# A change to a kernel

A Trainium2 kernel in raw Bass. Each change is traced through the code before it is run; then its result is given, and at the end why.

## The inputs

From the reference program:

~~~python
kernel_name = 'mk_conv_preact_d1_conv_nchw256_988218'
_drawn_inputs = setup_inputs
def setup_inputs(seed: int = 0):
    np.random.seed(seed)
    _w = jnp.asarray
    def _rec_inputs():
        import jax
        import jax.numpy as jnp
        _gk = jax.random.key(seed)
        x = -0.000125 + 0.9999 * jax.random.normal(jax.random.fold_in(_gk, 1), (8, 256, 128, 128), jnp.float32)
        return x
    x = _rec_inputs()
    def _L0_conv_setup():
        import jax, jax.numpy as jnp
        import numpy as np
        B, C, H, W = (8, 256, 128, 128)
        HEADS = 16
        HEADC = C // HEADS
        EPS = 1e-05
        def _layernorm(x, w, b):
            mean = jnp.mean(x, axis=-1, keepdims=True)
            std = jnp.std(x, axis=-1, keepdims=True, ddof=1)
            return (x - mean) / (std + EPS) * w + b
        key = jax.random.key(seed)
        k1, k2 = jax.random.split(key)
        x = jax.random.normal(k1, (B, C, H, W), dtype=jnp.float32)
        w_qkv = jax.random.normal(k2, (3 * C, C), dtype=jnp.float32) * (1.0 / np.sqrt(C))
        b_qkv = jnp.zeros((3 * C,), dtype=jnp.float32)
        kln_w = jnp.ones((HEADS, HEADC), dtype=jnp.float32)
        kln_b = jnp.zeros((HEADS, HEADC), dtype=jnp.float32)
        vln_w = jnp.ones((HEADS, HEADC), dtype=jnp.float32)
        vln_b = jnp.zeros((HEADS, HEADC), dtype=jnp.float32)
        return {'x': x, 'w_qkv': w_qkv, 'b_qkv': b_qkv, 'kln_w': kln_w, 'kln_b': kln_b, 'vln_w': vln_w, 'vln_b': vln_b}
    _L0_conv_all = _L0_conv_setup()
    _L0_conv_in = {k: v for k, v in _L0_conv_all.items() if k in ('w_qkv', 'b_qkv', 'kln_w', 'kln_b', 'vln_w', 'vln_b', )}
    del _L0_conv_all
    return {
        "x": x,
        "L0_conv_w_qkv": _L0_conv_in["w_qkv"],
        "L0_conv_b_qkv": _L0_conv_in["b_qkv"],
        "L0_conv_kln_w": _L0_conv_in["kln_w"],
        "L0_conv_kln_b": _L0_conv_in["kln_b"],
        "L0_conv_vln_w": _L0_conv_in["vln_w"],
        "L0_conv_vln_b": _L0_conv_in["vln_b"],
    }
def setup_inputs(seed=0):
    import zlib
    import numpy as np
    out = dict(_drawn_inputs(seed))
    spreads = {'L0_conv_b_qkv': (0.0, 0.1),
     'L0_conv_kln_w': (1.0, 0.2),
     'L0_conv_kln_b': (0.0, 0.1),
     'L0_conv_vln_w': (1.0, 0.2),
     'L0_conv_vln_b': (0.0, 0.1)}
    factors = {}
    for name, (base, spread) in spreads.items():
        noise = np.random.default_rng([zlib.crc32(name.encode()), seed]).standard_normal(out[name].shape)
        drawn = base * np.exp(spread * noise) if base else spread * noise
        out[name] = jnp.asarray(drawn.astype(out[name].dtype))
    for name, factor in factors.items():
        out[name] = (out[name] * factor).astype(out[name].dtype)
    return out
~~~

## The kernel

This version passes the check below.

~~~python
from contextlib import ExitStack
import concourse.bass as bass
from concourse import mybir
B, C, H, W = 8, 256, 128, 128
N = H * W
HEADS, D = 16, 16
J = D - 1
P = 128
HALVES = C // P
NG = 32
GROUP = C // NG
PAIR = 2 * 3 * D
PAIRS = HEADS // 2
GN_EPS, LN_EPS = 1e-5, 1e-5
KV = 2 * HEADS * J
TILE = 128
GT = 2
STEP = TILE * GT
UNIT = 2 * STEP
SLOT = 2 * UNIT
ISTEPS = N // STEP
IUNITS = N // UNIT
STEPS = B * ISTEPS
PACK = 32
LAG = 5
SHIFT = ISTEPS + LAG
ACC = 2
BATCH = 4
SINGLY = ISTEPS - BATCH
RING = 72
FREE = 8
KVS = 5
SIGS = 3
XAS = 3
XSS = 2
OUTS = 2
LAST_OUTS = STEPS - ISTEPS
STATS_OVER = 53
AGGR = STATS_OVER
MEAN = AGGR + 3
FOLD = 10
Y_SCALE = 64.0
W_SCALE = 1024.0
M_SCALE = 2048.0
TINY = 1e-30
C_MASK, C_AVG, C_KEPT = 0, 128, 256
C_HEL, C_QG, C_EG, C_QL, C_EL = 256, 316, 348, 380, 508
C_WIDTH = 636
fp32 = mybir.dt.float32
fp16 = mybir.dt.float16
ALU = mybir.AluOpType
ACT = mybir.ActivationFunctionType
AX = mybir.AxisListType
RMAX = bass.bass_isa.ReduceOp.max
def build(nc, x, w_qkv, b_qkv, kln_w, kln_b, vln_w, vln_b, consts, out):
    x_v = x.rearrange("b (a p) h w -> b p a (h w)", p=P)
    out_v = out.rearrange("b (a p) h w -> b p a (h w)", p=P)
    ctx = ExitStack()
    with ctx:
        def sb(name, shape, dt):
            return ctx.enter_context(nc.sbuf_tensor(name, shape, dt))
        def sem(name):
            return ctx.enter_context(nc.semaphore(name))
        ring = sb("ring", [P, RING, 2, HALVES, STEP], fp16)
        xa = sb("xa", [P, XAS, HALVES, UNIT], fp32)
        xs = sb("xs", [P, XSS, UNIT], fp32)
        o_sb = sb("o_sb", [P, OUTS, UNIT], fp32)
        kv = sb("kv", [P, KVS, GT, 2 * HEADS, D], fp32)
        sq = sb("sq", [P, GT * KV], fp32)
        sigma = sb("sigma", [P, SIGS, GT, 2 * HEADS], fp32)
        sig_kv = sb("sig_kv", [P, SIGS, GT, HEADS], fp32)
        w_hi = sb("w_hi", [P, HALVES, KV], fp16)
        w_lo = sb("w_lo", [P, HALVES, KV], fp16)
        bias = sb("bias", [P, KV], fp32)
        eps_h = sb("eps_h", [P, 2 * HEADS], fp32)
        tab = sb("tab", [P, C_KEPT], fp32)
        ident = sb("ident", [P, P], fp32)
        g_mat = sb("g_mat", [P, 2, C + 1], fp32)
        l_mat = sb("l_mat", [P, 2, P], fp32)
        l_sc = sb("l_sc", [P, 2, P], fp32)
        s_mat = sb("s_mat", [P, 2, P], fp32)
        u_mat = sb("u_mat", [P, 2, C + 1], fp32)
        m_hi = sb("m_hi", [P, 2, HALVES, P], fp16)
        m_lo = sb("m_lo", [P, 2, HALVES, P], fp16)
        stats = sb("stats", [P, HALVES, N // UNIT, 6], fp32)
        chan = sb("chan", [P, HALVES, 2], fp32)
        dev = sb("dev", [P, HALVES], fp32)
        dev2 = sb("dev2", [P, HALVES], fp32)
        gn_eps = sb("gn_eps", [P, 1], fp32)
        gl_max = sb("gl_max", [P, 4], fp32)
        gl_scale = sb("gl_scale", [P, 4], fp32)
        gl_inv = sb("gl_inv", [P, 4], fp32)
        row_scale = sb("row_scale", [P, 2], fp32)
        gmean = sb("gmean", [P, 2, HALVES], fp32)
        x_scale = sb("x_scale", [P, 2, HALVES], fp32)
        y_scale = sb("y_scale", [P, 2, HALVES], fp32)
        y_shift = sb("y_shift", [P, 2, HALVES], fp32)
        total = sb("total", [P, 2, HALVES], fp32)
        out_scale = sb("out_scale", [P, 2, HALVES], fp32)
        shift = sb("shift", [P, 2, HALVES], fp32)
        inv_total = sb("inv_total", [P, HALVES], fp32)
        f_row = sb("f_row", [P, HALVES], fp32)
        d_row = sb("d_row", [P, HALVES], fp32)
        words = ring[:, :, :, :, :].rearrange("p s l a t -> p (s l a t)").bitcast(fp32)
        room = words[:, 0:FREE * 2 * STEP]
        at = [0]
        def setup_room(rows, width):
            at[0] += width
            assert at[0] <= FREE * 2 * STEP
            return room[0:rows, at[0] - width:at[0]]
        tab2 = setup_room(P, C_WIDTH - C_KEPT)
        wt = setup_room(PAIR, PAIRS * (C + 1)).rearrange("p (t n) -> p t n", t=PAIRS)
        ones = setup_room(1, P)
        brow = setup_room(1, KV)
        klw = setup_room(PAIR, PAIRS)
        klb = setup_room(PAIR, PAIRS)
        lk = setup_room(PAIR, PAIRS * 32).rearrange("p (t n) -> p t n", t=PAIRS)
        vlw = setup_room(P, C)
        vlb = setup_room(P, C)
        wmax = setup_room(P, 3 * 32).rearrange("p (a n) -> p a n", a=3)
        amax = setup_room(P, 32)
        alpha = setup_room(P, 32)
        w0 = C_WIDTH - C_KEPT
        ws = room[:, w0:w0 + 3 * KV].rearrange("p (i n) -> p i n", i=3)
        lk2 = kv[0:PAIR, 0, :, :, :].rearrange("p a h j -> p (a h j)")[:, 0:PAIRS * 32]\
            .rearrange("p (t n) -> p t n", t=PAIRS)
        l_mat2 = kv[:, 1, :, :, :].rearrange("p a h j -> p (a h j)")[:, 0:2 * P].rearrange("p (g c) -> p g c", g=2)
        prod = ctx.enter_context(nc.psum_tensor("prod", [P, 4, 512], fp32))
        blend = ctx.enter_context(nc.psum_tensor("blend", [P, 2, 512], fp32))
        acc = ctx.enter_context(nc.psum_tensor("acc", [P, 512], fp32))
        small = ctx.enter_context(nc.psum_tensor("small", [P, 512], fp32))
        hel = tab2[0:PAIR, C_HEL - C_KEPT:C_HEL - C_KEPT + 60].rearrange("p (v x) -> p v x", v=2)
        avg = tab[:, C_AVG:C_AVG + P]
        mask = tab[:, C_MASK:C_MASK + P]
        consts_in = sem("consts_in")
        setup_cleared = sem("setup_cleared")
        setup_ident = sem("setup_ident")
        setup_lkw = sem("setup_lkw")
        setup_lkb = sem("setup_lkb")
        setup_lw = sem("setup_lw")
        setup_lb = sem("setup_lb")
        setup_l = sem("setup_l")
        setup_copied = sem("setup_copied")
        setup_alpha = sem("setup_alpha")
        setup_ws = sem("setup_ws")
        setup_hi = sem("setup_hi")
        setup_lo = sem("setup_lo")
        setup_inv = sem("setup_inv")
        setup_w = sem("setup_w")
        setup_g = sem("setup_g")
        setup_lk = sem("setup_lk")
        setup_amax = sem("setup_amax")
        setup_wmax = sem("setup_wmax")
        setup_brow = sem("setup_brow")
        setup_rows = sem("setup_rows")
        setup_scale = sem("setup_scale")
        act_setup = sem("act_setup")
        first_in = [sem(f"first_in{i}") for i in range(N // SLOT)]
        xa_in = [sem(f"xa_in{i}") for i in range(XAS)]
        xs_in = [sem(f"xs_in{i}") for i in range(XSS)]
        stored = [sem(f"stored{i}") for i in range(OUTS + XSS)]
        stats_done = sem("stats_done")
        chan_ready = sem("chan_ready")
        group_sum = sem("group_sum")
        std_ready = sem("std_ready")
        scale_ready = sem("scale_ready")
        normed = sem("normed")
        hi_ready = sem("hi_ready")
        split_ready = sem("split_ready")
        projected = sem("projected")
        biased = sem("biased")
        squared = sem("squared")
        summed = sem("summed")
        sigma_ready = sem("sigma_ready")
        pool_sig = sem("pool_sig")
        sig_kv_ready = sem("sig_kv_ready")
        inv_ready = sem("inv_ready")
        v_scaled = sem("v_scaled")
        kv_done = sem("kv_done")
        fold_ready = sem("fold_ready")
        fold_prod = sem("fold_prod")
        folded = sem("folded")
        s_ready = sem("s_ready")
        u_prod = sem("u_prod")
        u_ready = sem("u_ready")
        m_prod = sem("m_prod")
        m_ready = sem("m_ready")
        shift_prod = sem("shift_prod")
        shift_ready = sem("shift_ready")
        mixed = sem("mixed")
        evacuated = sem("evacuated")
        dve_step = sem("dve_step")
        block = ctx.enter_context(nc.Block())
        def first_slot(i):
            at = (FREE + 4 * i) * 2 * STEP
            return words[:, at:at + HALVES * SLOT].rearrange("p (a t) -> p a t", a=HALVES)
        def unit_x(v):
            if v < IUNITS:
                return first_slot(v // 2)[:, :, (v % 2) * UNIT:(v % 2 + 1) * UNIT]
            return xa[:, v % XAS, :, :]
        def step_x(s):
            return unit_x(s // 2)[:, :, (s % 2) * STEP:(s % 2 + 1) * STEP]
        def y_hi(s):
            return ring[:, s % RING, 0, :, :]
        def y_lo(s):
            return ring[:, s % RING, 1, :, :]
        def loads_of(v):
            return v // XAS - (IUNITS + (v - IUNITS) % XAS) // XAS + 1
        def out_place(k):
            if k < LAST_OUTS:
                return k % OUTS, k // OUTS
            i = (k - LAST_OUTS) % (OUTS + XSS)
            return i, (k - LAST_OUTS) // (OUTS + XSS) + (LAST_OUTS // OUTS if i < OUTS else 0)
        def out_at(k):
            i = out_place(k)[0]
            return o_sb[:, i, :] if i < OUTS else xs[:, i - OUTS, :]
        def batches(n):
            return n if n <= SINGLY else SINGLY + (n - SINGLY + BATCH - 1) // BATCH
        def chunks(j):
            n = 2 * IUNITS
            return range(n * min(j, STATS_OVER) // STATS_OVER, n * min(j + 1, STATS_OVER) // STATS_OVER)
        @block.sync
        def _(sp):
            for i in range(N // SLOT):
                if i == 4:
                    sp.wait_ge(consts_in, 16 * 10)
                sp.dma_start(first_slot(i), x_v[0, :, :, i * SLOT:(i + 1) * SLOT]).then_inc(first_in[i], 16)
            def load_unit(v):
                if v - XAS >= IUNITS:
                    sp.wait_ge(split_ready, 2 * (v - XAS) + 2)
                b, u = v // IUNITS, v % IUNITS
                sp.dma_start(xa[:, v % XAS, :, :], x_v[b, :, :, u * UNIT:(u + 1) * UNIT])\
                  .then_inc(xa_in[v % XAS], 16)
            def load_chunk(b, c):
                n = (b - 1) * 2 * IUNITS + c
                if n >= XSS:
                    sp.wait_ge(stats_done, 2 * IUNITS + n - XSS + 1)
                sp.dma_start(xs[:, n % XSS, :], x_v[b, :, c % 2, c // 2 * UNIT:(c // 2 + 1) * UNIT])\
                  .then_inc(xs_in[n % XSS], 16)
            def store(k):
                b, u, half = k // ISTEPS, k % ISTEPS // 2, k % 2
                sp.wait_ge(evacuated, k + 1)
                sp.dma_start(out_v[b, :, half, u * UNIT:(u + 1) * UNIT], out_at(k))\
                  .then_inc(stored[out_place(k)[0]], 16)
            for c in range(XSS):
                load_chunk(1, c)
            for s in range(STEPS + SHIFT):
                v = (s + 6) // 2
                if s % 2 == 0 and IUNITS <= v < B * IUNITS:
                    load_unit(v)
                b, j = (s + 1) // ISTEPS, (s + 1) % ISTEPS
                if b + 1 < B:
                    for c in chunks(j):
                        if b > 0 or c >= XSS:
                            load_chunk(b + 1, c)
                if s >= SHIFT:
                    store(s - SHIFT)
            for k in range(STEPS - OUTS - XSS, STEPS):
                i, before = out_place(k)
                sp.wait_ge(stored[i], 16 * (before + 1))
        @block.gpsimd
        def _(pool):
            nc.gpsimd.memset(ones, 1.0)
            nc.gpsimd.memset(klw, 0.0)
            nc.gpsimd.memset(klb, 0.0).then_inc(setup_cleared, 1)
            nc.gpsimd.memset(ident[:, :], 1.0).then_inc(setup_cleared, 1)
            pool.wait_ge(setup_cleared, 2)
            nc.gpsimd.affine_select(ident[:, :], ident[:, :], [[-1, P]], ALU.is_equal, 0.0, base=0,
                                    channel_multiplier=1).then_inc(setup_ident, 1)
            pool.wait_ge(consts_in, 16 * 10)
            qg = tab2[0:PAIR, C_QG - C_KEPT:C_QG - C_KEPT + 32]
            eg = tab2[0:PAIR, C_EG - C_KEPT:C_EG - C_KEPT + 32]
            wide = [PAIR, PAIRS, 32]
            nc.gpsimd.tensor_tensor(lk, qg[:, None, :].to_broadcast(wide), klw[:, :, None].to_broadcast(wide),
                                    ALU.mult).then_inc(setup_lkw, 1)
            nc.gpsimd.tensor_tensor(lk2, eg[:, None, :].to_broadcast(wide), klb[:, :, None].to_broadcast(wide),
                                    ALU.mult).then_inc(setup_lkb, 1)
            pool.wait_ge(setup_lkw, 1)
            pool.wait_ge(setup_lkb, 1)
            nc.gpsimd.tensor_tensor(lk, lk, lk2, ALU.add).then_inc(setup_lk, 1)
            ql = tab2[:, C_QL - C_KEPT:C_QL - C_KEPT + P]
            el = tab2[:, C_EL - C_KEPT:C_EL - C_KEPT + P]
            wide = [P, 2, P]
            nc.gpsimd.tensor_tensor(l_mat[:, :, :], ql[:, None, :].to_broadcast(wide),
                                    vlw.rearrange("p (g c) -> p g c", g=2), ALU.mult).then_inc(setup_lw, 1)
            nc.gpsimd.tensor_tensor(l_mat2, el[:, None, :].to_broadcast(wide),
                                    vlb.rearrange("p (g c) -> p g c", g=2), ALU.mult).then_inc(setup_lb, 1)
            pool.wait_ge(setup_lw, 1)
            pool.wait_ge(setup_lb, 1)
            nc.gpsimd.tensor_tensor(l_mat[:, :, :], l_mat[:, :, :], l_mat2, ALU.add).then_inc(setup_l, 1)
            pool.wait_ge(setup_wmax, 1)
            nc.gpsimd.partition_all_reduce(amax, wmax[:, 0, :], P, RMAX).then_inc(setup_amax, 1)
            pool.wait_ge(setup_alpha, 1)
            pool.wait_ge(setup_copied, 3)
            for i in range(3):
                w = ws[:, i, :].rearrange("p (h j) -> p h j", j=J)
                nc.gpsimd.tensor_tensor(w, w, alpha[:, :, None].to_broadcast([P, 2 * HEADS, J]),
                                        ALU.mult).then_inc(setup_ws, 1)
            for a in range(HALVES):
                pool.wait_ge(setup_hi, a + 1)
                nc.gpsimd.tensor_tensor(w_lo[:, a, :], ws[:, a, :], w_hi[:, a, :], ALU.subtract).then_inc(setup_lo, 1)
            def low(s):
                pool.wait_ge(hi_ready, s + 1)
                nc.gpsimd.tensor_tensor(y_lo(s), step_x(s), y_hi(s), ALU.subtract).then_inc(split_ready, 1)
            def sigmas(s):
                pool.wait_ge(sigma_ready, s + 1)
                i = s % KVS
                nc.gpsimd.tensor_tensor(kv[:, i, :, :, J], sigma[:, s % SIGS, :, :],
                                        eps_h[:, None, :].to_broadcast([P, GT, 2 * HEADS]),
                                        ALU.add).then_inc(pool_sig, 1)
                pool.wait_ge(pool_sig, s + 1)
                nc.gpsimd.tensor_tensor(sig_kv[:, s % SIGS, :, :], kv[:, i, :, 0:HEADS, J],
                                        kv[:, i, :, HEADS:, J], ALU.mult).then_inc(sig_kv_ready, 1)
            def scale_v(s):
                pool.wait_ge(inv_ready, s + 1)
                i = s % KVS
                v = kv[:, i, :, HEADS:, :]
                nc.gpsimd.tensor_tensor(v, v, sig_kv[:, s % SIGS, :, :, None].to_broadcast([P, GT, HEADS, D]),
                                        ALU.mult).then_inc(v_scaled, 1)
            low(0)
            low(1)
            for w in range(STEPS + 1):
                if w >= 1:
                    sigmas(w - 1)
                if w + 2 < STEPS:
                    low(w + 2)
                if w >= 1:
                    scale_v(w - 1)
        @block.scalar
        def _(act):
            act.dma_start(tab[:, :], consts[:, 0:C_KEPT]).then_inc(consts_in, 16)
            act.dma_start(tab2, consts[:, C_KEPT:]).then_inc(consts_in, 16)
            with nc.allow_non_contiguous_dma(reason="small parameters"):
                act.dma_start(wt[:, :, 0:C], w_qkv.rearrange("(t p) c -> p t c", p=PAIR)).then_inc(consts_in, 16)
                act.dma_start(wt[:, :, C:C + 1], b_qkv.rearrange("(t p one) -> p t one", p=PAIR, one=1)).then_inc(consts_in, 16)
                act.dma_start(vlw, vln_w.rearrange("(one h) d -> one (h d)", one=1).to_broadcast([P, C])).then_inc(consts_in, 16)
                act.dma_start(vlb, vln_b.rearrange("(one h) d -> one (h d)", one=1).to_broadcast([P, C])).then_inc(consts_in, 16)
                act.wait_ge(setup_cleared, 1)
                for row in range(2):
                    q0 = row * 3 * D
                    act.dma_start(klw[q0:q0 + D, :], kln_w.rearrange("(t r) d -> r d t", r=2)[row]).then_inc(consts_in, 16)
                    act.dma_start(klb[q0:q0 + D, :], kln_b.rearrange("(t r) d -> r d t", r=2)[row]).then_inc(consts_in, 16)
            act.wait_ge(setup_w, 1)
            nc.scalar.activation(brow, prod[0:1, 2, 0:KV], ACT.Copy).then_inc(setup_brow, 1)
            act.wait_ge(setup_g, 1)
            nc.scalar.activation(g_mat[:, 0, :], blend[:, 0, 0:C + 1], ACT.Copy).then_inc(act_setup, 1)
            nc.scalar.activation(g_mat[:, 1, :], blend[:, 1, 0:C + 1], ACT.Copy).then_inc(act_setup, 1)
            nc.scalar.activation(ws[:, 0, :], prod[:, 0, 0:KV], ACT.Copy).then_inc(setup_copied, 1)
            nc.scalar.activation(ws[:, 1, :], prod[:, 1, 0:KV], ACT.Copy).then_inc(setup_copied, 1)
            act.wait_ge(setup_w, 2)
            nc.scalar.activation(ws[:, 2, :], prod[:, 3, 0:KV], ACT.Copy).then_inc(setup_copied, 1)
            act.wait_ge(setup_ws, 3)
            for a in range(HALVES):
                nc.scalar.activation(w_hi[:, a, :], ws[:, a, :], ACT.Copy).then_inc(setup_hi, 1)
            nc.scalar.activation(bias[:, :], ws[:, 2, :], ACT.Copy, scale=Y_SCALE).then_inc(setup_hi, 1)
            def group_std(b):
                act.wait_ge(group_sum, 2 * b + 2)
                nc.scalar.activation(x_scale[:, b % 2, :], small[:, 0:HALVES], ACT.Sqrt,
                                     scale=1.0 / Y_SCALE ** 2, bias=gn_eps[:, 0:1]).then_inc(std_ready, 1)
            def normalise(v, a):
                b = v // IUNITS
                if v % IUNITS == 0 and a == 0:
                    act.wait_ge(scale_ready, b + 1)
                if v >= IUNITS:
                    act.wait_ge(xa_in[v % XAS], 16 * loads_of(v))
                t = unit_x(v)[:, a, :]
                nc.scalar.activation(t, t, ACT.Identity, scale=y_scale[:, b % 2, a:a + 1],
                                     bias=y_shift[:, b % 2, a:a + 1]).then_inc(normed, 1)
            def high(s):
                act.wait_ge(normed, 2 * (s // 2) + 2)
                if FREE <= s < RING:
                    act.wait_ge(split_ready, s - FREE + 4)
                if s >= RING:
                    act.wait_ge(mixed, (s - RING) // 2 * 2 + 2)
                nc.scalar.activation(y_hi(s), step_x(s), ACT.Copy).then_inc(hi_ready, 1)
            def squares(s):
                act.wait_ge(biased, s + 1)
                if s >= 1:
                    act.wait_ge(summed, s)
                nc.scalar.activation(sq[:, :].rearrange("p (t h j) -> p t h j", t=GT, j=J),
                                     kv[:, s % KVS, :, :, 0:J], ACT.Square).then_inc(squared, 1)
            def roots(s):
                act.wait_ge(summed, s + 1)
                t = sigma[:, s % SIGS, :, :]
                nc.scalar.activation(t, t, ACT.Sqrt, scale=1.0 / (D - 1)).then_inc(sigma_ready, 1)
            def evacuate(k):
                b, half = k // ISTEPS, k % 2
                if k % ISTEPS == 0:
                    act.wait_ge(shift_ready, b + 1)
                if k == LAST_OUTS:
                    act.wait_ge(stats_done, 2 * IUNITS * B)
                i, before = out_place(k)
                if before:
                    act.wait_ge(stored[i], 16 * before)
                act.wait_ge(mixed, k + 1)
                nc.scalar.activation(out_at(k), blend[:, half, :], ACT.Identity,
                                     scale=out_scale[:, b % 2, half:half + 1],
                                     bias=shift[:, b % 2, half:half + 1]).then_inc(evacuated, 1)
            def copy_u(b):
                act.wait_ge(u_prod, b + 1)
                nc.scalar.activation(u_mat[:, :, 0:C], small[:, :].rearrange("p (g c) -> p g c", g=2),
                                     ACT.Copy).then_inc(u_ready, 1)
                nc.scalar.activation(u_mat[:, :, C:C + 1], acc[:, 2 * P:2 * P + 2].rearrange("p (g c) -> p g c", g=2),
                                     ACT.Copy).then_inc(u_ready, 1)
            group_std(0)
            normalise(0, 0)
            high(0)
            high(1)
            normalise(1, 0)
            normalise(1, 1)
            high(2)
            normalise(2, 0)
            for w in range(STEPS + SHIFT - 1):
                b, j = w // ISTEPS, w % ISTEPS
                v, a = ((w + 5) // 2, 0) if w % 2 else ((w + 4) // 2, 1)
                if v < B * IUNITS:
                    normalise(v, a)
                if w < STEPS:
                    squares(w)
                if w + 1 >= SHIFT:
                    evacuate(w + 1 - SHIFT)
                if w + 3 < STEPS:
                    high(w + 3)
                if j == MEAN and b + 1 < B:
                    group_std(b + 1)
                if j == 1 and 1 <= b <= B:
                    copy_u(b - 1)
                if w < STEPS:
                    roots(w)
        @block.vector
        def _(dve):
            count = [0]
            def own(ins):
                count[0] += 1
                ins.then_inc(dve_step, 1)
                dve.wait_ge(dve_step, count[0])
            def first_stats(slots):
                for i in slots:
                    dve.wait_ge(first_in[i], 16)
                    for half in range(HALVES):
                        for h in range(SLOT // UNIT):
                            dve.bn_stats(stats[:, half, 2 * i + h, :],
                                         first_slot(i)[:, half, h * UNIT:(h + 1) * UNIT]).then_inc(stats_done, 1)
            dve.memset(acc[:, :], 0.0)
            dve.memset(gn_eps[:, :], GN_EPS / Y_SCALE ** 2)
            first_stats(range(0, 7))
            dve.wait_ge(setup_copied, 3)
            own(dve.tensor_reduce(wmax, ws.rearrange("p i (h j) -> p i h j", j=J), AX.X, ALU.max,
                                  apply_absolute_value=True))
            own(dve.tensor_tensor(wmax[:, 0, :], wmax[:, 0, :], wmax[:, 1, :], ALU.max))
            dve.tensor_tensor(wmax[:, 0, :], wmax[:, 0, :], wmax[:, 2, :], ALU.max).then_inc(setup_wmax, 1)
            dve.wait_ge(act_setup, 2)
            dve.wait_ge(setup_l, 1)
            own(dve.tensor_reduce(gl_max[:, 0:2], g_mat[:, :, 0:C], AX.X, ALU.max, apply_absolute_value=True))
            dve.tensor_reduce(gl_max[:, 2:4], l_mat[:, :, :], AX.X, ALU.max, apply_absolute_value=True).then_inc(setup_rows, 1)
            dve.wait_ge(setup_amax, 1)
            own(dve.tensor_scalar(amax, amax, TINY, None, ALU.max))
            own(dve.reciprocal(alpha, amax))
            own(dve.tensor_scalar(eps_h[:, :], alpha, LN_EPS * W_SCALE * Y_SCALE, None, ALU.mult))
            dve.tensor_scalar(alpha, alpha, W_SCALE, None, ALU.mult).then_inc(setup_alpha, 1)
            dve.wait_ge(setup_scale, 1)
            own(dve.tensor_scalar(gl_scale[:, :], small[:, 0:4], float(N), TINY, ALU.mult, ALU.max))
            own(dve.reciprocal(gl_inv[:, :], gl_scale[:, :]))
            own(dve.tensor_tensor(row_scale[:, :], gl_scale[:, 0:2], gl_scale[:, 2:4], ALU.mult))
            for g in range(2):
                dve.tensor_scalar(g_mat[:, g, :], g_mat[:, g, :], gl_inv[:, g:g + 1], None, ALU.mult)
                dve.tensor_scalar(l_mat[:, g, :], l_mat[:, g, :], gl_inv[:, 2 + g:3 + g], None, ALU.mult)
            def chunk_stats(b, c):
                n = (b - 1) * 2 * IUNITS + c
                dve.wait_ge(xs_in[n % XSS], 16 * (n // XSS + 1))
                dve.bn_stats(stats[:, c % 2, c // 2, :], xs[:, n % XSS, :]).then_inc(stats_done, 1)
            def channel_stats(b, a):
                if a == 0:
                    dve.wait_ge(stats_done, 2 * IUNITS * (b + 1))
                ins = dve.bn_aggr(chan[:, a, :], stats[:, a, :, :])
                if a == HALVES - 1:
                    ins.then_inc(chan_ready, 1)
            def group_mean(b):
                dve.wait_ge(group_sum, 2 * b + 1)
                own(dve.tensor_copy(gmean[:, b % 2, :], small[:, 0:HALVES]))
                own(dve.tensor_tensor(dev[:, :], chan[:, :, 0], gmean[:, b % 2, :], ALU.subtract))
                own(dve.tensor_tensor(dev2[:, :], dev[:, :], dev[:, :], ALU.mult))
                dve.tensor_tensor(dev[:, :], dev2[:, :], chan[:, :, 1], ALU.add).then_inc(chan_ready, 1)
            def group_scale(b):
                i = b % 2
                dve.wait_ge(std_ready, b + 1)
                own(dve.reciprocal(y_scale[:, i, :], x_scale[:, i, :]))
                dve.scalar_tensor_tensor(y_shift[:, i, :], gmean[:, i, :], -1.0, y_scale[:, i, :],
                                         ALU.mult, ALU.mult).then_inc(scale_ready, 1)
            def fold_rows(b):
                i = b % 2
                own(dve.scalar_tensor_tensor(total[:, i, :], x_scale[:, i, :], Y_SCALE, row_scale[:, :],
                                             ALU.mult, ALU.add))
                own(dve.reciprocal(inv_total[:, :], total[:, i, :]))
                own(dve.tensor_scalar(out_scale[:, i, :], total[:, i, :], 1.0 / (M_SCALE * Y_SCALE), None, ALU.mult))
                own(dve.scalar_tensor_tensor(f_row[:, :], row_scale[:, :], float(N), inv_total[:, :],
                                             ALU.mult, ALU.mult))
                own(dve.scalar_tensor_tensor(d_row[:, :], x_scale[:, i, :], Y_SCALE, inv_total[:, :],
                                             ALU.mult, ALU.mult))
                if b >= 1:
                    dve.wait_ge(shift_prod, b)
                dve.tensor_scalar(s_mat[:, 0, :], ident[:, :], f_row[:, 0:1], None, ALU.mult)
                dve.tensor_scalar(s_mat[:, 1, :], ident[:, :], f_row[:, 1:2], None, ALU.mult).then_inc(fold_ready, 1)
            def fold(b):
                dve.wait_ge(fold_prod, b + 1)
                dve.tensor_tensor(l_sc[:, :, :], l_mat[:, :, :],
                                  small[:, 0:2 * P].rearrange("p (g c) -> p g c", g=2), ALU.mult).then_inc(folded, 1)
            def add_bias(s):
                if s >= KVS:
                    dve.wait_ge(kv_done, batches(s - KVS + 1))
                dve.wait_ge(projected, s + 1)
                dve.tensor_tensor(
                    kv[:, s % KVS, :, :, 0:J],
                    prod[:, 2 * (s % 2):2 * (s % 2) + 2, 0:KV].rearrange("p t (h j) -> p t h j", j=J),
                    bias[:, :].rearrange("p (h j) -> p h j", j=J)[:, None, :, :].to_broadcast([P, GT, 2 * HEADS, J]),
                    ALU.add).then_inc(biased, 1)
            def sum_squares(s):
                dve.wait_ge(squared, s + 1)
                dve.tensor_reduce(sigma[:, s % SIGS, :, :],
                                  sq[:, :].rearrange("p (t h j) -> p t h j", t=GT, j=J),
                                  AX.X, ALU.add).then_inc(summed, 1)
            def invert(s):
                dve.wait_ge(sig_kv_ready, s + 1)
                dve.reciprocal(sig_kv[:, s % SIGS, :, :], sig_kv[:, s % SIGS, :, :]).then_inc(inv_ready, 1)
            def read_sums(b):
                dve.wait_ge(kv_done, batches(ISTEPS * (b + 1)))
                dve.tensor_tensor(s_mat[:, :, :], acc[:, 0:2 * P].rearrange("p (g c) -> p g c", g=2),
                                  mask[:, None, :].to_broadcast([P, 2, P]), ALU.mult).then_inc(s_ready, 1)
            def split_m(b):
                dve.wait_ge(m_prod, b + 1)
                for g in range(2):
                    part = small[:, g * (C + P):g * (C + P) + P]
                    own(dve.scalar_tensor_tensor(part, ident[:, :], d_row[:, g:g + 1], part, ALU.mult, ALU.add))
                if b >= 1:
                    dve.wait_ge(mixed, ISTEPS * b)
                hi = m_hi[:, :, :, :].rearrange("p g a c -> p (g a c)")
                lo = m_lo[:, :, :, :].rearrange("p g a c -> p (g a c)")
                own(dve.tensor_scalar(hi, small[:, :], M_SCALE, None, ALU.mult))
                dve.scalar_tensor_tensor(lo, small[:, :], M_SCALE, hi, ALU.mult, ALU.subtract).then_inc(m_ready, 1)
            def out_shift(b):
                i = b % 2
                dve.wait_ge(shift_prod, b + 1)
                own(dve.tensor_tensor(shift[:, i, :], acc[:, 2 * P + 2:2 * P + 4], total[:, i, :], ALU.mult))
                dve.tensor_tensor(shift[:, i, :], shift[:, i, :], gmean[:, i, :], ALU.add).then_inc(shift_ready, 1)
            first_stats(range(7, N // SLOT))
            for a in range(HALVES):
                channel_stats(0, a)
            group_mean(0)
            group_scale(0)
            dve.wait_ge(scale_ready, 1)
            first_half = unit_x(0)[:, 1, :]
            dve.tensor_scalar(first_half, first_half, gmean[:, 0, 1:2], y_scale[:, 0, 1:2],
                              ALU.subtract, ALU.mult).then_inc(normed, 1)
            for w in range(STEPS + 4):
                b, j = w // ISTEPS, w % ISTEPS
                if w < STEPS:
                    add_bias(w)
                if 1 <= w <= STEPS:
                    invert(w - 1)
                if j == 1 and b >= 1:
                    read_sums(b - 1)
                if j == 3 and b >= 1:
                    split_m(b - 1)
                if b + 1 < B:
                    for c in chunks(j):
                        chunk_stats(b + 1, c)
                    if AGGR <= j < AGGR + HALVES:
                        channel_stats(b + 1, j - AGGR)
                    if j == MEAN - 1:
                        group_mean(b + 1)
                    if j == MEAN + 1:
                        group_scale(b + 1)
                if j == FOLD and b < B:
                    fold_rows(b)
                if j == FOLD + 2 and b < B:
                    fold(b)
                if w < STEPS:
                    sum_squares(w)
                if j == 2 and b >= 1:
                    out_shift(b - 1)
        @block.tensor
        def _(pe):
            pe.wait_ge(consts_in, 16 * 10)
            pe.wait_ge(setup_lk, 1)
            for t in range(PAIRS):
                for a in range(HALVES):
                    o = prod[:, a, 0:KV].rearrange("p (v x) -> p v x", v=2)[:, :, 30 * t:30 * t + 30]
                    pe.matmul(o, wt[:, t, a * P:(a + 1) * P], hel, start=True, stop=True)
                o = prod[0:1, 2, 0:KV].rearrange("p (v x) -> p v x", v=2)[:, :, 30 * t:30 * t + 30]
                ins = pe.matmul(o, wt[:, t, C:C + 1], hel, start=True, stop=True)
            ins.then_inc(setup_w, 1)
            for t in range(PAIRS):
                r = 32 * (t % 4)
                ins = pe.matmul(blend[r:r + 32, t // 4, 0:C + 1], lk[:, t, :], wt[:, t, :], start=True, stop=True)
            ins.then_inc(setup_g, 1)
            pe.wait_ge(setup_brow, 1)
            pe.matmul(prod[:, 3, 0:KV], ones, brow, start=True, stop=True).then_inc(setup_w, 1)
            pe.wait_ge(setup_rows, 1)
            pe.matmul(small[:, 0:4], mask, gl_max[:, :], start=True, stop=True).then_inc(setup_scale, 1)
            pe.wait_ge(setup_ident, 1)
            pe.wait_ge(setup_hi, 3)
            pe.wait_ge(setup_lo, 2)
            def mean_over_group(b):
                pe.wait_ge(chan_ready, 2 * b + 1)
                pe.matmul(small[:, 0:HALVES], avg, chan[:, :, 0], start=True, stop=True).then_inc(group_sum, 1)
            def square_over_group(b):
                pe.wait_ge(chan_ready, 2 * b + 2)
                pe.matmul(small[:, 0:HALVES], avg, dev[:, :], start=True, stop=True).then_inc(group_sum, 1)
            def project(s, t):
                if t == 0:
                    pe.wait_ge(split_ready, s + 1)
                    if s >= 2:
                        pe.wait_ge(biased, s - 1)
                o = prod[:, 2 * (s % 2) + t, 0:KV]
                tok = slice(t * TILE, (t + 1) * TILE)
                for a in range(HALVES):
                    hi, lo = y_hi(s)[:, a, tok], y_lo(s)[:, a, tok]
                    pe.matmul(o, hi, w_hi[:, a, :], start=a == 0, stop=False)
                    pe.matmul(o, hi, w_lo[:, a, :], start=False, stop=False)
                    ins = pe.matmul(o, lo, w_hi[:, a, :], start=False, stop=a == HALVES - 1)
                if t == GT - 1:
                    ins.then_inc(projected, 1)
            def accumulate(first, count):
                pe.wait_ge(v_scaled, first + count)
                if first % ISTEPS == 0 and first > 0:
                    pe.wait_ge(s_ready, first // ISTEPS)
                    pe.wait_ge(shift_ready, first // ISTEPS)
                for s in range(first, first + count):
                    i = s % KVS
                    for t in range(GT):
                        for g in range(2):
                            for r in range(0, P, PACK):
                                h = 8 * g + r // D
                                ins = pe.matmul(acc[r:r + PACK, g * P + r:g * P + r + PACK],
                                                kv[:, i, t, h:h + PACK // D, :],
                                                kv[:, i, t, HEADS + h:HEADS + h + PACK // D, :],
                                                start=s % ISTEPS == 0 and t == 0 and g == 0,
                                                stop=s % ISTEPS == ISTEPS - 1 and t == GT - 1,
                                                skip_group_check=True)
                ins.then_inc(kv_done, 1)
            def mix(k):
                b, u, half = k // ISTEPS, k // 2, k % 2
                if k % ISTEPS == 0:
                    pe.wait_ge(m_ready, b + 1)
                if k >= 2:
                    pe.wait_ge(evacuated, k - 1)
                r = 2 * u % RING
                for a in range(HALVES):
                    hi, lo = ring[:, r:r + 2, 0, a, :], ring[:, r:r + 2, 1, a, :]
                    pe.matmul(blend[:, half, :], m_hi[:, half, a, :], hi, start=a == 0, stop=False)
                    pe.matmul(blend[:, half, :], m_hi[:, half, a, :], lo, start=False, stop=False)
                    ins = pe.matmul(blend[:, half, :], m_lo[:, half, a, :], hi, start=False,
                                    stop=a == HALVES - 1)
                ins.then_inc(mixed, 1)
            def spread_rows(b):
                pe.wait_ge(fold_ready, b + 1)
                for g in range(2):
                    ins = pe.matmul(small[:, g * P:(g + 1) * P], mask, s_mat[:, g, :], start=True, stop=True)
                ins.then_inc(fold_prod, 1)
            def multiply_u(b):
                pe.wait_ge(s_ready, b + 1)
                for g in range(2):
                    pe.matmul(small[:, g * C:(g + 1) * C], s_mat[:, g, :], g_mat[:, g, 0:C], start=True, stop=True)
                for g in range(2):
                    ins = pe.matmul(acc[:, 2 * P + g:2 * P + g + 1], s_mat[:, g, :], g_mat[:, g, C:C + 1],
                                    start=True, stop=True, skip_group_check=True)
                ins.then_inc(u_prod, 1)
            def multiply_m(b):
                pe.wait_ge(u_ready, 2 * (b + 1))
                pe.wait_ge(folded, b + 1)
                for g in range(2):
                    for a in range(HALVES):
                        o = small[:, g * C + a * P:g * C + (a + 1) * P]
                        ins = pe.matmul(o, u_mat[:, g, a * P:(a + 1) * P], l_sc[:, g, :], start=True, stop=True)
                ins.then_inc(m_prod, 1)
            def multiply_shift(b):
                for g in range(2):
                    ins = pe.matmul(acc[:, 2 * P + 2 + g:2 * P + 3 + g], l_sc[:, g, :], u_mat[:, g, C:C + 1],
                                    start=True, stop=True, skip_group_check=True)
                ins.then_inc(shift_prod, 1)
            def unread(count):
                for _ in range(count):
                    pe.matmul(blend[:, 0, 0:KV], w_hi[:, 0, 0:P], w_hi[:, 1, :], start=True, stop=True)
            pe.wait_ge(stats_done, 48)
            unread(24)
            mean_over_group(0)
            square_over_group(0)
            unread(16)
            for s in range(STEPS + SHIFT):
                b, j = s // ISTEPS, s % ISTEPS
                if s >= SHIFT:
                    mix(s - SHIFT)
                if b + 1 < B and j == MEAN:
                    mean_over_group(b + 1)
                if b + 1 < B and j == MEAN + 1:
                    square_over_group(b + 1)
                if b < B and j == FOLD + 2:
                    spread_rows(b)
                if 1 <= b <= B and j == 3:
                    multiply_m(b - 1)
                    multiply_shift(b - 1)
                if ACC < s <= SINGLY + ACC:
                    accumulate(s - ACC - 1, 1)
                if s < STEPS:
                    project(s, 0)
                if 1 <= b <= B and j == 2:
                    multiply_u(b - 1)
                if s < STEPS:
                    project(s, 1)
                if SINGLY + ACC < s < STEPS + ACC and (s - ACC) % BATCH == BATCH - 1:
                    accumulate(s - ACC - BATCH + 1, BATCH)
def _tables():
    import numpy as np
    q = np.zeros((D, J))
    for j in range(J):
        q[:j + 1, j] = 1.0 / np.sqrt((j + 1) * (j + 2))
        q[j + 1, j] = -(j + 1) / np.sqrt((j + 1) * (j + 2))
    t = np.zeros((P, C_WIDTH))
    for h in range(2):
        for kind in range(2):
            r = 48 * h + 16 * (1 + kind)
            t[r:r + D, C_HEL + 30 * kind + J * h:C_HEL + 30 * kind + J * (h + 1)] = q
        t[48 * h:48 * h + D, C_QG + 16 * h:C_QG + 16 * h + J] = q
        t[48 * h:48 * h + D, C_EG + 16 * h + J] = 1.0
    for h in range(8):
        s = slice(16 * h, 16 * h + 16)
        t[16 * h:16 * h + J, C_QL + 16 * h:C_QL + 16 * h + 16] = q.T
        t[16 * h + J, C_EL + 16 * h:C_EL + 16 * h + 16] = 1.0
        t[s, C_MASK + 16 * h:C_MASK + 16 * h + 16] = 1.0 / N
    for g in range(P // GROUP):
        t[GROUP * g:GROUP * (g + 1), C_AVG + GROUP * g:C_AVG + GROUP * (g + 1)] = 1.0 / GROUP
    return t.astype(np.float32)
_INS = ["x", "L0_conv_w_qkv", "L0_conv_b_qkv", "L0_conv_kln_w", "L0_conv_kln_b", "L0_conv_vln_w", "L0_conv_vln_b"]
def kernel(**inputs):
    import numpy as _np
    import concourse.bacc as _bacc
    from concourse import mybir as _mybir
    from concourse.bass_utils import run_bass_kernel_spmd as _run
    nc = _bacc.Bacc("TRN2", target_bir_lowering=False, num_devices=1)
    arrays, args = {}, []
    for name in _INS:
        a = _np.ascontiguousarray(inputs[name])
        arrays[f"in_{name}"] = a
        args.append(nc.dram_tensor(f"in_{name}", a.shape, _mybir.dt.from_np(a.dtype), kind="ExternalInput").ap())
    tables = _tables()
    arrays["in_tables"] = tables
    args.append(nc.dram_tensor("in_tables", tables.shape, fp32, kind="ExternalInput").ap())
    args.append(nc.dram_tensor("out_0", (B, C, H, W), fp32, kind="ExternalOutput").ap())
    build(nc, *args)
    r = _run(nc, [arrays], core_ids=[0])
    return r.results[0]["out_0"]
~~~

## The check

Each version is built for the chip and then run in the instruction-level simulator with its race detector on. The run must end, and the outputs must be finite and agree with the reference within bounds. A version can fail by a data race, a semaphore race, a deadlock, NaN or inf, wrong values, a read of memory that it has not written, or a refusal by the build. The simulator fills memory that was never written with NaN and refuses most reads of bytes that still belong to an earlier tile.

## Change 1, to the kernel above

~~~diff
--- before.py
+++ after.py
@@ -110,7 +110,7 @@
             return room[0:rows, at[0] - width:at[0]]
         tab2 = setup_room(P, C_WIDTH - C_KEPT)
         wt = setup_room(PAIR, PAIRS * (C + 1)).rearrange("p (t n) -> p t n", t=PAIRS)
-        ones = setup_room(1, P)
+        ones = setup_room(32, P)
         brow = setup_room(1, KV)
         klw = setup_room(PAIR, PAIRS)
         klb = setup_room(PAIR, PAIRS)
@@ -118,10 +118,13 @@
         vlw = setup_room(P, C)
         vlb = setup_room(P, C)
         wmax = setup_room(P, 3 * 32).rearrange("p (a n) -> p a n", a=3)
-        amax = setup_room(P, 32)
         alpha = setup_room(P, 32)
         w0 = C_WIDTH - C_KEPT
         ws = room[:, w0:w0 + 3 * KV].rearrange("p (i n) -> p i n", i=3)
+        spare = kv[:, 2, :, :, :].rearrange("p a h j -> p (a h j)")
+        rows = spare[0:PAIRS, 0:3 * PAIR].rearrange("p (i n) -> p i n", i=3)
+        top = spare[0:32, 3 * PAIR:3 * PAIR + 1]
+        spread = spare[0:32, 3 * PAIR + 1:3 * PAIR + 33]
         lk2 = kv[0:PAIR, 0, :, :, :].rearrange("p a h j -> p (a h j)")[:, 0:PAIRS * 32]\
             .rearrange("p (t n) -> p t n", t=PAIRS)
         l_mat2 = kv[:, 1, :, :, :].rearrange("p a h j -> p (a h j)")[:, 0:2 * P].rearrange("p (g c) -> p g c", g=2)
@@ -145,7 +148,10 @@
         setup_ws = sem("setup_ws")
         setup_hi = sem("setup_hi")
         setup_lo = sem("setup_lo")
-        setup_inv = sem("setup_inv")
+        setup_turned = sem("setup_turned")
+        setup_kl = sem("setup_kl")
+        setup_top = sem("setup_top")
+        setup_spread = sem("setup_spread")
         setup_w = sem("setup_w")
         setup_g = sem("setup_g")
         setup_lk = sem("setup_lk")
@@ -222,8 +228,6 @@
         @block.sync
         def _(sp):
             for i in range(N // SLOT):
-                if i == 4:
-                    sp.wait_ge(consts_in, 16 * 10)
                 sp.dma_start(first_slot(i), x_v[0, :, :, i * SLOT:(i + 1) * SLOT]).then_inc(first_in[i], 16)
             def load_unit(v):
                 if v - XAS >= IUNITS:
@@ -261,13 +265,12 @@
         @block.gpsimd
         def _(pool):
             nc.gpsimd.memset(ones, 1.0)
-            nc.gpsimd.memset(klw, 0.0)
-            nc.gpsimd.memset(klb, 0.0).then_inc(setup_cleared, 1)
+            nc.gpsimd.memset(rows, 0.0).then_inc(setup_cleared, 1)
             nc.gpsimd.memset(ident[:, :], 1.0).then_inc(setup_cleared, 1)
             pool.wait_ge(setup_cleared, 2)
             nc.gpsimd.affine_select(ident[:, :], ident[:, :], [[-1, P]], ALU.is_equal, 0.0, base=0,
                                     channel_multiplier=1).then_inc(setup_ident, 1)
-            pool.wait_ge(consts_in, 16 * 10)
+            pool.wait_ge(setup_kl, 3)
             qg = tab2[0:PAIR, C_QG - C_KEPT:C_QG - C_KEPT + 32]
             eg = tab2[0:PAIR, C_EG - C_KEPT:C_EG - C_KEPT + 32]
             wide = [PAIR, PAIRS, 32]
@@ -288,8 +291,6 @@
             pool.wait_ge(setup_lw, 1)
             pool.wait_ge(setup_lb, 1)
             nc.gpsimd.tensor_tensor(l_mat[:, :, :], l_mat[:, :, :], l_mat2, ALU.add).then_inc(setup_l, 1)
-            pool.wait_ge(setup_wmax, 1)
-            nc.gpsimd.partition_all_reduce(amax, wmax[:, 0, :], P, RMAX).then_inc(setup_amax, 1)
             pool.wait_ge(setup_alpha, 1)
             pool.wait_ge(setup_copied, 3)
             for i in range(3):
@@ -332,14 +333,17 @@
             act.dma_start(tab2, consts[:, C_KEPT:]).then_inc(consts_in, 16)
             with nc.allow_non_contiguous_dma(reason="small parameters"):
                 act.dma_start(wt[:, :, 0:C], w_qkv.rearrange("(t p) c -> p t c", p=PAIR)).then_inc(consts_in, 16)
-                act.dma_start(wt[:, :, C:C + 1], b_qkv.rearrange("(t p one) -> p t one", p=PAIR, one=1)).then_inc(consts_in, 16)
                 act.dma_start(vlw, vln_w.rearrange("(one h) d -> one (h d)", one=1).to_broadcast([P, C])).then_inc(consts_in, 16)
                 act.dma_start(vlb, vln_b.rearrange("(one h) d -> one (h d)", one=1).to_broadcast([P, C])).then_inc(consts_in, 16)
                 act.wait_ge(setup_cleared, 1)
-                for row in range(2):
-                    q0 = row * 3 * D
-                    act.dma_start(klw[q0:q0 + D, :], kln_w.rearrange("(t r) d -> r d t", r=2)[row]).then_inc(consts_in, 16)
-                    act.dma_start(klb[q0:q0 + D, :], kln_b.rearrange("(t r) d -> r d t", r=2)[row]).then_inc(consts_in, 16)
+                act.dma_start(rows[:, 0, :], b_qkv.rearrange("(t p) -> t p", p=PAIR)).then_inc(consts_in, 16)
+                for i, kln in ((1, kln_w), (2, kln_b)):
+                    act.dma_start(rows[:, i, :].rearrange("t (r d) -> t r d", r=2)[:, :, 0:D],
+                                  kln.rearrange("(t r) d -> t r d", r=2)).then_inc(consts_in, 16)
+            act.wait_ge(setup_turned, 1)
+            nc.scalar.activation(klw, small[0:PAIR, PAIRS:2 * PAIRS], ACT.Copy).then_inc(setup_kl, 1)
+            nc.scalar.activation(klb, small[0:PAIR, 2 * PAIRS:3 * PAIRS], ACT.Copy).then_inc(setup_kl, 1)
+            nc.scalar.activation(wt[:, :, C], small[0:PAIR, 0:PAIRS], ACT.Copy).then_inc(setup_kl, 1)
             act.wait_ge(setup_w, 1)
             nc.scalar.activation(brow, prod[0:1, 2, 0:KV], ACT.Copy).then_inc(setup_brow, 1)
             act.wait_ge(setup_g, 1)
@@ -443,23 +447,26 @@
                                          first_slot(i)[:, half, h * UNIT:(h + 1) * UNIT]).then_inc(stats_done, 1)
             dve.memset(acc[:, :], 0.0)
             dve.memset(gn_eps[:, :], GN_EPS / Y_SCALE ** 2)
-            first_stats(range(0, 7))
+            first_stats(range(0, 12))
             dve.wait_ge(setup_copied, 3)
             own(dve.tensor_reduce(wmax, ws.rearrange("p i (h j) -> p i h j", j=J), AX.X, ALU.max,
                                   apply_absolute_value=True))
             own(dve.tensor_tensor(wmax[:, 0, :], wmax[:, 0, :], wmax[:, 1, :], ALU.max))
             dve.tensor_tensor(wmax[:, 0, :], wmax[:, 0, :], wmax[:, 2, :], ALU.max).then_inc(setup_wmax, 1)
+            dve.wait_ge(setup_top, 1)
+            own(dve.tensor_reduce(top, small[0:32, 128:128 + P], AX.X, ALU.max))
+            own(dve.tensor_scalar(top, top, TINY, None, ALU.max))
+            dve.tensor_scalar(spread, ident[0:32, 0:32], top, None, ALU.mult).then_inc(setup_spread, 1)
             dve.wait_ge(act_setup, 2)
             dve.wait_ge(setup_l, 1)
             own(dve.tensor_reduce(gl_max[:, 0:2], g_mat[:, :, 0:C], AX.X, ALU.max, apply_absolute_value=True))
             dve.tensor_reduce(gl_max[:, 2:4], l_mat[:, :, :], AX.X, ALU.max, apply_absolute_value=True).then_inc(setup_rows, 1)
             dve.wait_ge(setup_amax, 1)
-            own(dve.tensor_scalar(amax, amax, TINY, None, ALU.max))
-            own(dve.reciprocal(alpha, amax))
+            own(dve.reciprocal(alpha, small[:, 256:256 + 32]))
             own(dve.tensor_scalar(eps_h[:, :], alpha, LN_EPS * W_SCALE * Y_SCALE, None, ALU.mult))
             dve.tensor_scalar(alpha, alpha, W_SCALE, None, ALU.mult).then_inc(setup_alpha, 1)
             dve.wait_ge(setup_scale, 1)
-            own(dve.tensor_scalar(gl_scale[:, :], small[:, 0:4], float(N), TINY, ALU.mult, ALU.max))
+            own(dve.tensor_scalar(gl_scale[:, :], acc[:, 0:4], float(N), TINY, ALU.mult, ALU.max))
             own(dve.reciprocal(gl_inv[:, :], gl_scale[:, :]))
             own(dve.tensor_tensor(row_scale[:, :], gl_scale[:, 0:2], gl_scale[:, 2:4], ALU.mult))
             for g in range(2):
@@ -542,7 +549,7 @@
                 dve.wait_ge(shift_prod, b + 1)
                 own(dve.tensor_tensor(shift[:, i, :], acc[:, 2 * P + 2:2 * P + 4], total[:, i, :], ALU.mult))
                 dve.tensor_tensor(shift[:, i, :], shift[:, i, :], gmean[:, i, :], ALU.add).then_inc(shift_ready, 1)
-            first_stats(range(7, N // SLOT))
+            first_stats(range(12, N // SLOT))
             for a in range(HALVES):
                 channel_stats(0, a)
             group_mean(0)
@@ -580,7 +587,12 @@
                     out_shift(b - 1)
         @block.tensor
         def _(pe):
-            pe.wait_ge(consts_in, 16 * 10)
+            pe.wait_ge(consts_in, 16 * 8)
+            pe.wait_ge(setup_ident, 1)
+            for i in range(3):
+                ins = pe.matmul(small[0:PAIR, i * PAIRS:(i + 1) * PAIRS], rows[:, i, :], ident[0:PAIRS, 0:PAIRS],
+                                start=True, stop=True)
+            ins.then_inc(setup_turned, 1)
             pe.wait_ge(setup_lk, 1)
             for t in range(PAIRS):
                 for a in range(HALVES):
@@ -594,10 +606,13 @@
                 ins = pe.matmul(blend[r:r + 32, t // 4, 0:C + 1], lk[:, t, :], wt[:, t, :], start=True, stop=True)
             ins.then_inc(setup_g, 1)
             pe.wait_ge(setup_brow, 1)
-            pe.matmul(prod[:, 3, 0:KV], ones, brow, start=True, stop=True).then_inc(setup_w, 1)
+            pe.matmul(prod[:, 3, 0:KV], ones[0:1, :], brow, start=True, stop=True).then_inc(setup_w, 1)
+            pe.wait_ge(setup_wmax, 1)
+            pe.matmul(small[0:32, 128:128 + P], wmax[:, 0, :], ident[:, :], start=True, stop=True).then_inc(setup_top, 1)
+            pe.wait_ge(setup_spread, 1)
+            pe.matmul(small[:, 256:256 + 32], ones, spread, start=True, stop=True).then_inc(setup_amax, 1)
             pe.wait_ge(setup_rows, 1)
-            pe.matmul(small[:, 0:4], mask, gl_max[:, :], start=True, stop=True).then_inc(setup_scale, 1)
-            pe.wait_ge(setup_ident, 1)
+            pe.matmul(acc[:, 0:4], mask, gl_max[:, :], start=True, stop=True).then_inc(setup_scale, 1)
             pe.wait_ge(setup_hi, 3)
             pe.wait_ge(setup_lo, 2)
             def mean_over_group(b):
@@ -681,8 +696,8 @@
             def unread(count):
                 for _ in range(count):
                     pe.matmul(blend[:, 0, 0:KV], w_hi[:, 0, 0:P], w_hi[:, 1, :], start=True, stop=True)
-            pe.wait_ge(stats_done, 48)
-            unread(24)
+            pe.wait_ge(stats_done, 52)
+            unread(20)
             mean_over_group(0)
             square_over_group(0)
             unread(16)
~~~

### Trace

**1. Hunks in order.**
- `setup_room`: `ones` widens to [32, 128], `amax` goes. In `kv` slot 2 `spare` gets views `rows` [8, 3, 96], `top` [32, 1] and `spread` [32, 32].
- Semaphores: `setup_inv` goes; `setup_turned`, `setup_kl`, `setup_top` and `setup_spread` come.
- Sync: the `consts_in` wait before slot 4 goes.
- Pool: clears `rows` instead of `klw`/`klb`; waits `setup_kl` 3; loses `partition_all_reduce`.
- ACT: three DMAs into `rows` replace five parameter DMAs; three copies from `small`.
- DVE: first statistics cover 12 slots; `top`, `spread`; `alpha` from `small`; `gl_scale` from `acc`.
- PE: three turning matmuls into `small`, one into `small[0:32, 128:256]`, one into `small[:, 256:288]`, the scale product into `acc[:, 0:4]`; `stats_done` 52.

**2. Room and views.** Words: 380 + 2056 + 128 + 480 + 8 + 8 + 256 + 256 + 256 + 96 + 32 = 3956, under the 8·2·256 = 4096 of the assert. `spare` has 2·32·16 = 1024 words; `rows` takes 0..287, `top` 288, `spread` 289..320. The views are disjoint. `lk2` uses slot 0 and `l_mat2` slot 1, so slot 2 is free during setup.

**3. DMA count.** ACT issues `tab`, `tab2`, `wt`, `vlw`, `vlb` (5), then `rows` 0, 1, 2: total 8, and PE waits `16 * 8`. Every DMA must finish to reach 128, so no partial mix can meet it. Does any reader now lack a wait? Pool reads `tab2`, `vlw` and `vlb` after `setup_kl` 3, which ACT raises after `setup_turned`, which PE raises after 128. The chain holds. The removed Sync wait guarded no memory: `first_slot(4)` starts at word (8+16)·512, beyond the room.

**4. Clearing `rows`.** Can a DMA write into `rows` before the memset lands? ACT waits `setup_cleared` 1, and that semaphore gets increments from the `rows` memset and the `ident` memset. Could the second meet the wait first? The Trainium skill's GPSIMD page says each core starts instruction N+1 only after its share of N and completion needs all eight cores, so the second cannot complete before the first. The first increment is the `rows` memset. The unsignalled memset of `ones` precedes both, hence is also covered by anything that follows `setup_ident`.

**5. Layout of the turned parameters.** `rows[:, i, :]` viewed as t, r=2, d=48, sliced to 0:16, gives [8, 2, 16]; the source `"(t r) d -> t r d"` is [8, 2, 16]. So `rows[t, i, 48r + d]` = kln[2t + r, d]. The bias row is b_qkv[96t + p], 8·96 = 768. The matmul has K=8, M=96, N=8: out[m, n] = rows[n, i, m]. So `klw[48r + d, t]` = kln_w[2t + r, d], as the old DMAs placed it, with zeros elsewhere from the memset. All 288 columns on eight partitions are written before PE reads them. Three `start=True` matmuls in one bank touch separate columns and nothing accumulates, so clearing bits harms nothing.

**6. Copies on ACT.** Columns are 0:8 bias, 8:16 `klw`, 16:24 `klb`, matching `i` order. `wt[:, :, C]` is [96, 8], and the w_qkv DMA wrote only 0:C. PE reads `wt[:, t, C:C + 1]` after `setup_lk`, which Pool raises after `setup_kl` 3; the third increment is that copy. PE writes `small` again only after that same wait, so ACT's reads of the bank are over.

**7. Wait cycle?** Pool clears → ACT DMAs → PE turns → ACT `setup_kl` 3 → Pool `lk` → PE `setup_w` 1, `setup_g` → ACT `setup_brow`, copies → PE `setup_w` 2 → ACT third `ws`, `setup_copied` 3 → DVE `setup_wmax` → PE `setup_top` → DVE `setup_spread` → PE `setup_amax`. DVE meanwhile needs `act_setup` 2 and `setup_l`, both raised by engines not waiting on it; then `setup_rows` → PE `setup_scale`. DVE passes `setup_amax` and raises `setup_alpha` → Pool `setup_ws` → ACT `setup_hi` → Pool `setup_lo` → PE. PE's waits `setup_spread`, `setup_rows`, `setup_hi` come in the order DVE feeds them. No cycle appears.

**8. The new cross-partition maximum.** `wmax[:, 0, :]` [128, 32] against `ident` gives out[m, n] = wmax[n, m] in `small[0:32, 128:256]`. Reducing along X gives the maximum over 128 partitions per head. `top` is clamped under `own` waits, needed because the Trainium skill warns that a DVE `[P,1]` operand read behind its writer is stale; the second `own` precedes the use of `top` as scalar. `ident` reaches DVE through PE's `setup_ident` wait and `setup_top`. `spread` is diag(top); `ones` [32, 128] by `spread` yields top[n] on every partition. `reciprocal` gives `alpha`, all 32 columns written. One PSUM input per DVE instruction is legal, and the SBUF operands start at partition 0.

**9. Bank order in `small`.** PE's `ones` matmul waits `setup_spread`, after DVE's read. While DVE reads `small[:, 256:288]`, PE may issue the scale matmul; its target is now `acc`, another bank. The next `small` writer, `mean_over_group(0)`, waits `chan_ready`, later than that read.

**10. `acc[:, 0:4]`.** DVE cleared `acc` to zero so that off-diagonal cells are finite; now columns 0..3 hold the scale product on 128 partitions. Does that leak? `read_sums` multiplies `acc[:, 0:256]` by `mask`. For partitions 0..31 those columns are overwritten: `start` at t=0, g=0 clears the bits of quadrant 0 and writes columns 0:32. For partitions 32..127 mask is zero in columns 0..3, since blocks are 16 wide, and the product is finite. For g=1 `start` is False, but the g=0 matmul of that same quadrant cleared the whole bank's bits, so it overwrites. DVE's memset precedes PE's write via `setup_rows`; DVE's read precedes `accumulate` via `v_scaled` long after.

**11. Statistics counts.** Each slot gives 2·2 = 4 increments; 12 slots give 48, the remaining four reach 64. PE's 52 is met by slot 12, which DVE runs after `setup_scale`, already raised by PE. `channel_stats(0, 0)` waits 64. `unread(20)` writes `blend` bank 0 after ACT's `g_mat` copies (`setup_hi` follows them), and reads `w_hi`, complete by `setup_hi` 3.

**12. Reuse of borrowed bytes.** `add_bias(2)` writes `kv` slot 2 after `projected` 3, behind PE's reads of `rows` and `spread`. ACT's `high(0)` onto ring slots holding the room follows `scale_ready`, after DVE's `setup_amax`, PE's last room read. `alpha` at words 3924..3955 lies in ring slot 7, last read by Pool before `setup_ws` 3, which ACT has awaited. `ws` at 380..1819 overlies `wt`; ACT writes it after `setup_g`, when all `wt` matmuls are done. `brow` uses `ones[0:1, :]`, K=1 on both sides.

**13. Weighing.** Shapes, counts and order agree everywhere. The riskiest new access is the scale product placed in the zeroed accumulator bank; `mask[:, None, :].to_broadcast([P, 2, P])` in `read_sums` and the `start` of each quadrant close it. The forecast is that the version should pass, with a small remainder for builder rules not printed.

Verdict before the run: it passes the check (chance of passing: 92 in 100).

### Result

The version passed the check. It also gave the right result on a Trainium2 chip.

## Why change 1 passed

A near version failed with a data race:

~~~text
PsumBankConflict: PSUM bank conflict (core 0): PE WRITE(small) and the earlier DVE READ(small) both use PSUM bank 7, partitions 0-31, and nothing orders them: the earlier instruction is DVE instruction #59 and engine PE is only synchronized with DVE instructions through #58.
Prior Instruction I-13303 : DVE Reciprocal wait:S[setup_amax]>=1 out=[dt.float32@ring_set+3924:[[36864, 128], [1, 32]]] in=[dt.float32@small_set+256:[[512, 128], [1, 32]]]  update:S[dve_step]++1
[cut]
~~~

From that version to this one:

~~~diff
--- before.py
+++ after.py
@@ -467,5 +467,5 @@
             dve.tensor_scalar(alpha, alpha, W_SCALE, None, ALU.mult).then_inc(setup_alpha, 1)
             dve.wait_ge(setup_scale, 1)
-            own(dve.tensor_scalar(gl_scale[:, :], small[:, 0:4], float(N), TINY, ALU.mult, ALU.max))
+            own(dve.tensor_scalar(gl_scale[:, :], acc[:, 0:4], float(N), TINY, ALU.mult, ALU.max))
             own(dve.reciprocal(gl_inv[:, :], gl_scale[:, :]))
             own(dve.tensor_tensor(row_scale[:, :], gl_scale[:, 0:2], gl_scale[:, 2:4], ALU.mult))
@@ -613,5 +613,5 @@
             pe.matmul(small[:, 256:256 + 32], ones, spread, start=True, stop=True).then_inc(setup_amax, 1)
             pe.wait_ge(setup_rows, 1)
-            pe.matmul(small[:, 0:4], mask, gl_max[:, :], start=True, stop=True).then_inc(setup_scale, 1)
+            pe.matmul(acc[:, 0:4], mask, gl_max[:, :], start=True, stop=True).then_inc(setup_scale, 1)
             pe.wait_ge(setup_hi, 3)
             pe.wait_ge(setup_lo, 2)
~~~

The weakest place is the pair of PSUM products on either side of `pe.wait_ge(setup_rows, 1)`. PE writes `small[:, 256:256 + 32]` and raises `setup_amax`; DVE then reads those columns in `own(dve.reciprocal(alpha, small[:, 256:256 + 32]))`. DVE raises `setup_rows` before that read, so PE's wait proves nothing about the reciprocal, and PE may issue the scale product while DVE is still reading.

In the near version that product went to `small[:, 0:4]`: other columns, but the same bank. The message names this pair, a PE write of `small` and the DVE Reciprocal #59 on bank 7, with PE synchronised only through #58. The PSUM page gives the rule: two engines must not use one bank and quadrant at the same time, whatever the address.

Here the product goes to `acc[:, 0:4]`, another bank, and DVE reads it there after `setup_scale`. The next PE write to `small`, in `mean_over_group(0)`, waits on `chan_ready`, which DVE raises after the read.

The values left in `acc` do no harm: `mask` is zero in columns 0 to 3 outside the first head's rows, and the first `start` product overwrites those rows.

In the earlier kernel `small[:, 0:4]` was safe because the maximum came from Pool into SBUF `amax`, so the reciprocal read no PSUM.

The trace in hindsight. The forecast was right. Step 9 decided it: it saw that PE may issue the scale product while DVE reads `small[:, 256:288]`, and closed that by the move to `acc`. Step 10 closed the cost of the move, the leftover values in the accumulator bank. The recounts agree: 3956 words, 8 DMAs for 128, and 48 then 52 increments of `stats_done`. The run settles step 4's doubt about the shared `setup_cleared` and step 7's about a cycle for the checker; the chip run gave the right result.

To carry over. When a reduction moves from SBUF into a PSUM bank that already serves another product, check that the next matmul into that bank waits on something raised after the last read of it; a semaphore raised before that read does not order them, even with disjoint columns.
